# A change to a kernel

A Trainium2 kernel in Tile. Each change is traced through the code before it is run; then its result is given, and at the end why.

## The inputs

From the reference program:

~~~python
kernel_name = 'mk_hybrid_d2_jaxref_r8_b82ba6'
~~~

The reference program's inputs, by name, type and shape:

~~~text
L0_attn_a_x: float32 [4, 512, 256]
L0_attn_a_wq: float32 [256, 3072]
L0_attn_a_wkv_a: float32 [256, 128]
L0_attn_a_kv_norm_w: float32 [64]
L0_attn_a_wkv_b: float32 [64, 4096]
L0_attn_a_wo: float32 [2048, 256]
L0_attn_b_g_norm: float32 [256]
L0_attn_b_Wq: float32 [256, 2048]
L0_attn_b_Wkv: float32 [256, 256]
L0_attn_b_Wout: float32 [2048, 256]
L0_attn_b_g_out: float32 [256]
L0_ffn_weight: float32 [256, 256]
L0_ffn_scale: float32 [256]
L1_attn_a_Wq: float32 [256, 128]
L1_attn_a_Wk: float32 [256, 128]
L1_attn_a_Wv: float32 [256, 256]
L1_attn_a_Wg: float32 [256, 256]
L1_attn_a_Wgk1: float32 [256, 16]
L1_attn_a_Wgk2: float32 [16, 128]
L1_attn_a_bgk2: float32 [128]
L1_attn_a_norm_w: float32 [16]
L1_attn_a_Wo: float32 [256, 256]
L1_attn_b_lora_start_indices: int32 [4]
L1_attn_b_Wq: float32 [256, 256]
L1_attn_b_Aq: float32 [4, 16, 256]
L1_attn_b_Bq: float32 [4, 256, 16]
L1_attn_b_Wk: float32 [256, 256]
L1_attn_b_Ak: float32 [4, 16, 256]
L1_attn_b_Bk: float32 [4, 256, 16]
L1_attn_b_Wv: float32 [256, 256]
L1_attn_b_Av: float32 [4, 16, 256]
L1_attn_b_Bv: float32 [4, 256, 16]
L1_attn_b_Wo: float32 [256, 256]
L1_attn_b_Ao: float32 [4, 16, 256]
L1_attn_b_Bo: float32 [4, 256, 16]
L1_ffn_workspace: float32 [16, 256]
L1_ffn_compete_w: float32 [16, 256]
L1_ffn_compete_b: float32 [16]
L1_ffn_write_w: float32 [256, 256]
L1_ffn_write_b: float32 [256]
L1_ffn_in_proj_w: float32 [768, 256]
L1_ffn_in_proj_b: float32 [768]
L1_ffn_out_proj_w: float32 [256, 256]
L1_ffn_out_proj_b: float32 [256]
L1_ffn_ig_w: float32 [1, 256]
L1_ffn_ig_b: float32 [1]
L1_ffn_norm_pre_w: float32 [256]
L1_ffn_norm_post_w: float32 [256]
~~~

## The kernel

This version passes the check below. Parts that the changes do not touch are left out, as marked.

~~~python
from contextlib import ExitStack, contextmanager
import numpy as np
import concourse.bass as bass
import concourse.tile as tile
from concourse import mybir
from concourse.masks import make_causal_mask, make_identity
F32 = mybir.dt.float32
I32 = mybir.dt.int32
U32 = mybir.dt.uint32
AF = mybir.ActivationFunctionType
ALU = mybir.AluOpType
AX = mybir.AxisListType
P = 128
B = 4
T = 512
D = 256
NI = T // P
NC = D // P
H = 16
class Model:
# ... lines 21 to 36 left out
    def pool(self, name, bufs=1, **kw):
        return self.tc.tile_pool(name=name, bufs=bufs, reuse_waits="tile", **kw)
# ... lines 39 to 42 left out
    def part(self, at, parts, cols):
        t, n = at
        at[1] += cols
        assert at[1] <= t.shape[1]
        return t[:parts, n : n + cols]
    def load(self, pool, name):
        ap = self.a[name]
        rows, cols = ap.shape
        if isinstance(pool, list):
            t = self.part(pool, min(rows, P), max(rows // P, 1) * cols)
            if rows > P:
# ... lines 54 to 56 left out
        elif rows > P:
            t = pool.tile([P, rows // P, cols], F32, name=f"w_{name}", tag=f"w_{name}")
            self.nc.sync.dma_start(out=t, in_=ap.rearrange("(c p) n -> p c n", p=P))
        else:
            t = pool.tile([rows, cols], F32, name=f"w_{name}", tag=f"w_{name}")
# ... lines 62 to 83 left out
    def psum(self, name, **banks):
        with self.pool(name, 1, space=bass.MemoryType.PSUM) as self.pp:
            self.banks = banks
            yield
    @contextmanager
    def norms(self, name, **bufs):
        with self.pool(name, 1) as self.norm:
            self.norm_bufs = bufs
            yield
    def ps(self, tag="acc"):
        return self.pp.tile([P, 512], F32, name=f"ps_{tag}", tag=tag, bufs=self.banks[tag])
    def evac(self, out, in_, scale=None):
        self.n_evac += 1
        if self.n_evac % 2:
            if scale is None:
# ... lines 99 to 101 left out
        elif scale is None:
# ... lines 103 to 105 left out
    def rpow(self, out, in_, mul, eps, tmp, wide=None):
# ... lines 107 to 113 left out
        if wide is None:
# ... lines 115 to 122 left out
    def moments(self, src):
        nc = self.nc
        st = self.small.tile([P, NI, 6], F32, name="ln_st", tag="ln_st")
        mv = self.small.tile([P, NI, 2], F32, name="ln_mv", tag="ln_mv")
        for i in range(NI):
            nc.vector.bn_stats(out=st[:, i, :], in_=src[:, i, :])
            nc.vector.bn_aggr(out=mv[:, i, :], in_=st[:, i, :])
# ... lines 130 to 132 left out
    def layernorm(self, dst, src, by_scalar=False):
        nc = self.nc
        mv, rstd = self.moments(src)
        if by_scalar:
            off = self.small.tile([P, NI], F32, name="ln_off", tag="ln_off")
            nc.vector.scalar_tensor_tensor(off, mv[:, :, 0], -1.0, rstd, op0=ALU.mult, op1=ALU.mult)
            for i in range(NI):
                nc.scalar.activation(
                    dst[:, i, :], src[:, i, :], AF.Identity, bias=off[:, i : i + 1], scale=rstd[:, i : i + 1]
                )
            return mv, rstd
        for i in range(NI):
            nc.vector.tensor_scalar(
                dst[:, i, :], src[:, i, :], mv[:, i, 0:1], rstd[:, i : i + 1],
                op0=ALU.subtract, op1=ALU.mult,
            )
    def turned(self, src, dst, copy=None):
        pt = self.two()
        for c in range(NC):
            for i in range(NI):
                self.nc.tensor.transpose(pt[:, c, i * P : (i + 1) * P], src[:, i, c * P : (c + 1) * P], self.ident)
        (copy or self.nc.scalar.copy)(dst, pt)
    def norm_tiles(self, pool=None):
        xn = self.norm.tile([P, NI, D], F32, name="xn", tag="xn", bufs=self.norm_bufs["xn"])
        if pool:
            return xn, pool.tile([P, NC, T], F32, name="own_xt", tag="own_xt")
        return xn, self.norm.tile([P, NC, T], F32, name="xt", tag="xt", bufs=self.norm_bufs["xt"])
    def normed(self, b, pool=None, by_scalar=False):
        xn, xt = self.norm_tiles(pool)
        self.layernorm(xn, self.x[b], by_scalar)
        self.turned(xn, xt)
        return xt
    def mm(self, out, pairs):
# ... lines 166 to 173 stand in the diff
        return self.pp.tile([P, 2, T], F32, name="ps_two", tag="two", bufs=self.banks["two"])
    def st(self):
        return self.pp.tile([P, 2, T], F32, name="ps_st", tag="st", bufs=self.banks["st"])
    def masked(self, sc, n, nmax):
        self.nc.vector.tensor_tensor_reduce(
            out=sc[:, :n], in0=sc[:, :n], in1=self.mask[:, T - n :], scale=-1.0, scalar=3.0e38,
            op0=ALU.add, op1=ALU.min, accum_out=nmax,
        )
    SWAP = [(m + 16) % 32 for m in range(32)]
    def mla(self, shared, woven):
        nc, tc = self.nc, self.tc
        scale = (128 + 64) ** -0.5
        R = 64
        NG = H // 2
        with self.pool("mla_w", 1) as wp, self.pool("mla_2", 2) as p2:
# ... lines 189 to 215 left out
            def fold_out(g0):
                if g0 == 0:
                    folded["wy"] = p2.tile([P, NG, D], F32, name="wy", tag="wy", bufs=1)
# ... lines 219 to 224 left out
            def rope(dst, pa, mul):
                t1 = p2.tile([P, T], F32, name="rope1", tag="rope1", bufs=1)
                t2 = p2.tile([P, T], F32, name="rope2", tag="rope2", bufs=1)
                nc.vector.scalar_tensor_tensor(t1, pa, mul, cos, op0=ALU.mult, op1=ALU.mult)
                nc.vector.scalar_tensor_tensor(t2, pa, mul, sin, op0=ALU.mult, op1=ALU.mult)
                t3 = p2.tile([P, T], F32, name="rope3", tag="rope3", bufs=1)
# ... lines 231 to 236 left out
            def prepare(b, part):
                s = seqs[b]
                if part == 0:
                    s.xt = self.normed(b, p2)
                elif part == 1:
                    pk = self.ps()
                    for i in range(NI):
                        self.mm(
                            pk[:, i * R : (i + 1) * R],
                            [(s.xt[:, c, i * P : (i + 1) * P], wkv[:, c, :]) for c in range(NC)],
                        )
                    s.kv = p2.tile([P, NI, 2, R], F32, name="kv", tag="kv")
                    nc.vector.tensor_copy(s.kv[:, :, 0, :], pk[:, : NI * R].rearrange("p (i r) -> p i r", r=R))
                    sq = p2.tile([P, NI, R], F32, name="kvsq", tag="kvsq")
                    nc.vector.tensor_tensor(sq, s.kv[:, :, 0, :], s.kv[:, :, 0, :], op=ALU.mult)
                    rs = self.small.tile([P, NI], F32, name="kvrs", tag="kvrs")
                    nc.vector.tensor_reduce(rs, sq, axis=AX.X, op=ALU.add)
                    self.rpow(rs, rs, 1.0 / R, 1e-6, self.tmps())
                    for i in range(NI):
                        nc.vector.tensor_scalar_mul(s.kv[:, i, 0, :], s.kv[:, i, 0, :], rs[:, i : i + 1])
                    nc.gpsimd.tensor_copy(s.kv[:, :, 1, :], s.kv[:, :, 0, :])
                elif part == 2:
                    pa = self.ps()
                    self.mm(pa, [(kpa[:, c, :], s.xt[:, c, :]) for c in range(NC)])
                    s.kpe = p2.tile([P, T], F32, name="kpe", tag="kpe")
                    rope(s.kpe, pa, scale)
                elif part == 3:
                    pt = self.ps()
                    for i in range(NI):
                        nc.tensor.transpose(
                            pt[:, i * P : (i + 1) * P], s.kv[:, i, :, :].rearrange("p k r -> p (k r)"), self.ident
                        )
                    s.kvt = p2.tile([P, T], F32, name="kvt", tag="kvt")
                    nc.vector.tensor_scalar(s.kvt, pt, nw, scale, op0=ALU.mult, op1=ALU.mult)
            def queries(b, g):
                cols = slice(g * P, (g + 1) * P)
# ... lines 273 to 281 left out
            def scores(b, g, i):
# ... lines 283 to 285 left out
                rows = slice(i * P, n)
                sc = self.two()
                for q, key, first in ((qx, s.kvt, True), (qy, s.kpe, False)):
                    for k in range(2):
                        r = slice(k * R, (k + 1) * R)
                        nc.tensor.matmul(sc[:, k, :n], lhsT=q[r, rows], rhs=key[r, :n], start=first, stop=not first)
# ... lines 292 to 294 left out
                pr = p2.tile([P, 2, T], F32, name="prob", tag="prob", bufs=4)
# ... lines 296 to 307 left out
            def turn(b, g, i, pr):
# ... lines 309 to 312 left out
                for k in range(2):
                    for j in range(i + 1):
                        keys = slice(j * P, (j + 1) * P)
# ... lines 316 to 319 left out
            def values(b, g):
                s, prt = seqs[b], prts.pop((b, g))
                if g == 0:
                    s.ot = p2.tile([P, NG, T], F32, name="ot", tag="ot", bufs=1)
                po = self.ps()
                for j in range(NI):
                    for k in range(2):
                        nc.tensor.matmul(
                            po[k * R : (k + 1) * R, j * P :], lhsT=s.kv[:, j, 0, :], rhs=prt[:, k, j, j * P :],
                            start=j == 0, stop=j == NI - 1,
                        )
                self.evac(s.ot[:, g, :], po)
            def output(b, i):
                py = self.ps()
                ot, wy = seqs[b].ot, folded["wy"]
                self.mm(py[:, :D], [(ot[:, g, i * P : (i + 1) * P], wy[:, g, :]) for g in range(NG)])
                nc.vector.tensor_tensor(self.x[b][:, i, :], self.x[b][:, i, :], py[:, :D], op=ALU.add)
            for part in range(4):
                prepare(0, part)
# ... lines 339 to 344 left out
            for n in range(len(steps) + LAG + 4):
                if n < len(steps):
# ... lines 347 to 356 left out
                    if b + 1 < B and i in (1, 3) and g in (4, 5):
                        prepare(b + 1, (g - 4) * 2 + (i == 3))
# ... lines 359 to 363 left out
                for late in range(2):
                    m = n - LAG - 2 - late
                    if 0 <= m < len(steps) and steps[m][1:] == (NG - 1, NI - 1):
                        output(steps[m][0], 2 * late)
                        output(steps[m][0], 2 * late + 1)
                if n in woven:
                    next(woven[n], None)
    def ffn_steps(self, b, pause=True):
        nc = self.nc
        w, s = self.ffn_w, self.ffn_s
        eps = 1e-7
        xn, xt = self.norm_tiles()
        self.layernorm(xn, self.x[b])
        p2 = self.norm
        if pause:
            yield
        self.turned(xn, xt)
        yield
        py = self.two().rearrange("p a (i d) -> p (a i) d", d=D)
        for i in range(NI):
            self.mm(py[:, i, :], [(xt[:, c, i * P : (i + 1) * P], w[:, c, :]) for c in range(NC)])
        y = p2.tile([P, NI, D], F32, name="fy", tag="fy")
        ss = self.small.tile([P, NI], F32, name="f_ss", tag="f_ss")
        nc.vector.tensor_tensor(y, py, s.unsqueeze(1).to_broadcast([P, NI, D]), op=ALU.mult)
        for i in range(NI):
            sq = p2.tile([P, D], F32, name="fsq", tag="fsq")
            nc.scalar.activation(sq, y[:, i, :], AF.Square, accum_out=ss[:, i : i + 1])
        n = self.small.tile([P, NI], F32, name="f_n", tag="f_n")
        nc.vector.tensor_scalar_max(ss, ss, 1e-30)
        self.rpow(n, ss, 1.0, 0.0, self.tmps())
        nc.vector.tensor_tensor(n, n, ss, op=ALU.mult)
        v = self.small.tile([P, NI], F32, name="f_v", tag="f_v")
        nc.vector.tensor_scalar_max(v, n, eps)
        f = self.small.tile([P, NI], F32, name="f_f", tag="f_f")
        nc.scalar.activation(f, v, AF.Tanh)
        self.logs()
        nc.vector.tensor_scalar_add(v, v, eps)
        nc.vector.reciprocal(v, v)
        nc.vector.tensor_tensor(f, f, v, op=ALU.mult)
        nc.vector.tensor_tensor(n, n, f, op=ALU.mult)
        nc.vector.tensor_scalar_max(n, n, eps)
        nc.vector.reciprocal(n, n)
        nc.vector.tensor_scalar(n, n, 0.99, 1.0, op0=ALU.mult, op1=ALU.min)
        nc.vector.tensor_tensor(f, f, n, op=ALU.mult)
        for i in range(NI):
            nc.vector.scalar_tensor_tensor(
                self.x[b][:, i, :], y[:, i, :], f[:, i : i + 1], self.x[b][:, i, :], op0=ALU.mult, op1=ALU.add
            )
        yield
# ... lines 413 to 427 left out
        self.xn_first = self.norm.tile([P, NI, D], F32, name="xn", tag="xn", bufs=self.norm_bufs["xn"])
        self.doubly(self.xn_first, 0)
        yield
    def cos_load(self, shared):
        nc = self.nc
        at = shared("s4a")
        w = {"gn": self.load_col(at, "cos_gn"), "go": self.load_row(at, "cos_go", P)}
        w |= {"wkv": self.load(at, "cos_wkv"), "wq": self.load(shared("s16a"), "cos_wq")}
        w["wo"] = self.load(shared("s16b"), "cos_wo")
        w["spread"] = self.part(at, P, P)
# ... lines 438 to 441 left out
    def cos(self, w, woven):
        nc, tc = self.nc, self.tc
        wq, wkv, wo, spread = (w[n] for n in ("wq", "wkv", "wo", "spread"))
        NB = H // 4
        with self.pool("cos_2", 2) as p2:
            def normed(b):
                if b == 0:
                    return self.xn_first
                xn = p2.tile([P, NI, D], F32, name="cxn", tag="cxn", bufs=1)
                self.doubly(xn, b)
                return xn
            def turned(xn):
                xt = p2.tile([P, NC, T], F32, name="own_xt", tag="own_xt")
                def gained(dst, pt):
                    for c in range(NC):
                        nc.vector.tensor_scalar_mul(dst[:, c, :], pt[:, c, :], w["gn"][:, c : c + 1])
                self.turned(xn, xt, gained)
                return xt
            def keys(xt):
# ... lines 461 to 471 left out
                sq = p2.tile([P, NI, P], F32, name="cksq", tag="cksq", bufs=1)
                nc.vector.tensor_tensor(sq, k, k, op=ALU.mult)
                rk = self.small.tile([P, NI], F32, name="crk", tag="crk")
                nc.vector.tensor_reduce(rk, sq, axis=AX.X, op=ALU.add)
# ... lines 476 to 479 left out
            def turn(k):
                pt = self.ps()
# ... lines 482 to 486 left out
            class Batch:
                def __init__(self, n):
                    self.b, self.h0 = n // NB, n % NB * 4
            bs = [Batch(n) for n in range(B * NB)]
            seq = {}
            def project(t, pair):
                if pair == 0:
                    t.q = p2.tile([P, 4, T], F32, name="cq", tag="cq")
                    t.sq = [None, None]
                xt = seq[t.b]["xt"]
                pq = self.two()
                for k in range(2):
                    h = t.h0 + pair * 2 + k
                    self.mm(pq[:, k, :], [(wq[:, c, h * P : (h + 1) * P], xt[:, c, :]) for c in range(NC)])
                sq = t.sq[pair] = p2.tile([P, 2, T], F32, name="csq", tag="csq")
                nc.scalar.activation(sq, pq, AF.Square)
                nc.vector.tensor_copy(t.q[:, pair * 2 : pair * 2 + 2, :], pq)
            def rows(parts):
                pr = self.ps()
# ... lines 506 to 508 left out
            def spread_rows(r, dst):
                for pair in range(2):
                    pb = self.two()
                    for k in range(2):
                        g = slice((pair * 2 + k) * 32, (pair * 2 + k + 1) * 32)
                        nc.tensor.matmul(pb[:, k, :], lhsT=spread[g, :], rhs=r[g, :], start=True, stop=True)
                    part = dst[:, pair * 2 : pair * 2 + 2, :]
                    nc.vector.tensor_tensor(part, part, pb, op=ALU.mult)
            def query_norms(t):
                pr = rows([t.sq[k // 2][:, k % 2, :] for k in range(4)])
                t.rn = p2.tile([P, T], F32, name="crn", tag="crn")
                self.rpow(
                    t.rn, pr, 1.0 / 16, 1e-12 / 4096,
                    [p2.tile([P, T], F32, name=f"crp{k}", tag=f"crp{k}", bufs=1) for k in range(2)],
                )
            def scores(t, k, pair):
                if k == 0 and pair == 0:
                    t.es = p2.tile([P, 4, T], F32, name="es", tag="es")
                    t.o = p2.tile([P, 4, T], F32, name="cot", tag="cot")
                if pair == 0:
# ... lines 529 to 531 left out
                for n in range(2):
                    j = pair * 2 + n
                    self.mm(sc[:, n, :], [(kt[:, j * P : (j + 1) * P], t.q[:, k, :])])
                nc.scalar.activation(t.e[:, pair * 2 : pair * 2 + 2, :], sc, AF.Exp)
            def values(t, k):
                po = self.ps()
                v = seq[t.b]["v"]
                self.mm(po, [(v[:, j, :], t.e[:, j, :]) for j in range(NI)])
                nc.vector.tensor_copy(t.o[:, k, :], po)
# ... lines 541 to 543 left out
            def sums(t):
                pr = rows([t.es[:, k, :] for k in range(4)])
                t.rd = p2.tile([P, T], F32, name="crd", tag="crd", bufs=1)
                nc.vector.reciprocal(t.rd, pr)
            ys = {}
            def output(t):
                b = t.b
                py = self.two().rearrange("p a (i d) -> p (a i) d", d=D)
                for i in range(NI):
                    self.mm(py[:, i, :], [(t.o[:, k, i * P : (i + 1) * P], wo[:, t.h0 + k, :]) for k in range(4)])
                if t.h0 == 0:
                    ys[b] = p2.tile([P, NI, D], F32, name="cy", tag="cy", bufs=1)
                    nc.scalar.copy(ys[b], py)
                else:
                    nc.vector.tensor_tensor(ys[b], ys[b], py, op=ALU.add)
                if t.h0 == H - 4:
                    y = ys.pop(b)
                    if b == B - 1:
                        mv, rstd = self.moments(y)
                        for i in range(NI):
                            nc.vector.scalar_tensor_tensor(
                                y[:, i, :], y[:, i, :], mv[:, i, 0:1], w["go"], op0=ALU.subtract, op1=ALU.mult
                            )
                            nc.vector.scalar_tensor_tensor(
                                self.x[b][:, i, :], y[:, i, :], rstd[:, i : i + 1], self.x[b][:, i, :],
                                op0=ALU.mult, op1=ALU.add,
                            )
                        return
                    self.layernorm(y, y)
                    nc.gpsimd.tensor_tensor(y, y, w["go"].unsqueeze(1).to_broadcast([P, NI, D]), op=ALU.mult)
                    nc.gpsimd.tensor_tensor(self.x[b], self.x[b], y, op=ALU.add)
            def enter(b, part):
                if part == 0:
                    seq[b] = {"xn": normed(b)}
                else:
                    s = seq[b]
                    s["xt"] = turned(s["xn"])
                    s["k"], s["v"] = keys(s["xt"])
            if True:
# ... lines 583 to 591 left out
                for n, t in enumerate(bs + [None]):
                    nxt = bs[n + 1] if n + 1 < len(bs) else None
                    prev = bs[n - 1] if n else None
                    for k in range(4):
# ... lines 596 to 598 left out
                        if t and t.b + 1 < B and (n % NB, k) in ((1, 3), (2, 1)):
                            enter(t.b + 1, k == 1)
                        if nxt and k < 2:
                            if n:
                                project(nxt, k)
                            if k == 1 and nxt.h0 == 0:
                                seq[nxt.b]["kt"] = turn(seq[nxt.b]["k"])
                        if prev and k == 1:
                            sums(prev)
                        if nxt and k == 2:
                            query_norms(nxt)
                        if prev and k == 2:
                            spread_rows(prev.rd, prev.o)
                        if nxt and k == 3:
                            spread_rows(nxt.rn, nxt.q)
                        if t:
                            values(t, k)
                        if prev and k == 3:
                            output(prev)
                        if (n, k) in woven:
                            next(woven[n, k], None)
    def gla_load(self, shared):
        at = shared("s4b")
        w = {n: self.load(at, f"gla_{n}") for n in ("g1t", "g2", "rep", "sum", "heads")}
        w |= {n: self.load_col(at, f"gla_{n}") for n in ("bg", "nw")}
        at = shared("s8")
        w |= {n: self.load(at, f"gla_{n}") for n in ("wq", "wk", "wv", "wg", "wo")}
        return w
    def gla_fold(self, w):
# ... lines 628 to 632 left out
        for c in range(NC):
            pz = self.ps()
            self.mm(pz[:, :P], [(g1[:, c * P : (c + 1) * P], w["g2"])])
            self.evac(w["wz"][:, c, :], pz[:, :P])
    def gla_stage(self, w):
# ... lines 638 to 641 left out
        DV, NB = 16, 4
# ... lines 643 to 645 left out
        def proj(out, w, xt, cols=slice(0, P)):
            self.mm(out, [(w[:, c, cols], xt[:, c, :]) for c in range(NC)])
        def tiles(place):
            def tile(name, n):
                if isinstance(place, list):
                    t = self.part(place, P, n * T)
                else:
                    bufs = 1 if name in ("gz", "gaz") else 2
                    t = place.tile([P, n * T], F32, name=name, tag=name, bufs=bufs)
                return t.rearrange("p (n t) -> p n t", t=T) if n > 1 else t
            return tile
        def prepare(b, part, place):
# ... lines 658 to 663 stand in the diff
                z, az = tile("gz", 1), tile("gaz", 1)
                nc.scalar.activation(z, pz, AF.Identity, bias=bg)
                nc.scalar.activation(az, z, AF.Abs)
                nc.scalar.activation(az, az, AF.Exp, scale=-1.0)
                nc.scalar.activation(az, az, AF.Ln, bias=1.0)
                nc.vector.scalar_tensor_tensor(z, z, 0.0, az, op0=ALU.min, op1=ALU.subtract)
                s.dec = tile("gdec", 1)
                nc.scalar.activation(s.dec, z, AF.Exp, scale=1.0 / 16)
            elif part == 2:
                pv = self.two()
                for c in range(NC):
                    proj(pv[:, c, :], wv, s.xt, slice(c * P, (c + 1) * P))
                s.v = tile("gv", NC)
                nc.scalar.copy(s.v, pv)
            else:
                if part == 3:
                    s.qk = tile("gqk", 2)
                n = part - 3
                pq = self.two()[:, 0, :]
                proj(pq, (wq, wk)[n], s.xt)
                nc.scalar.copy(s.qk[:, n, :], pq)
        def run(order, extra, p2, p3):
            def gate(b):
                s = seqs[b]
                pg = self.two()
                for c in range(NC):
                    proj(pg[:, c, :], wg, s.xt, slice(c * P, (c + 1) * P))
                s.g = p2.tile([P, NC, T], F32, name="gg", tag="gg")
                nc.scalar.activation(s.g, pg, AF.Sigmoid)
                self.logs()
                nc.vector.tensor_tensor(s.g, s.g, pg, op=ALU.mult)
            def states(b, n, pair):
# ... lines 696 to 699 left out
                pv = self.st()
                for m in range(2):
                    r = pair * 2 + m
                    g = slice(r * 32, (r + 1) * 32)
                    nc.tensor.matmul(pv[:, m, :], lhsT=rep[g, odd, :], rhs=s.v[g, c, :], start=True, stop=True)
                nc.vector.tensor_tensor(pv, pv, k, op=ALU.mult)
                st = p3.tile([P, 2, T], F32, name="gs", tag="gs", bufs=3)
                for m in range(2):
                    nc.vector.tensor_tensor_scan(
# ... lines 709 to 715 stand in the diff
                c, odd = n // 2, n % 2
                if odd == 0:
                    s.po = s.po if c else []
                    s.po.append(self.ps())
                for r in range(4):
                    nc.tensor.matmul(
                        s.po[c][r * 32 : (r + 1) * 32, :], lhsT=summ[:, odd, :], rhs=qs[r // 2][:, r % 2, :],
                        start=odd == 0, stop=odd == 1,
                    )
                if odd:
                    if c == 0:
# ... lines 727 to 732 stand in the diff
            def output(b, part):
                s = seqs[b]
                if part == 0:
                    pr = self.ps()
                    self.mm(pr, [(w["heads"], s.sq[:, c, :]) for c in range(NC)])
                    s.rs = p2.tile([P, T], F32, name="grs", tag="grs", bufs=1)
                    a, t = [p2.tile([P, T], F32, name=f"grp{k}", tag=f"grp{k}", bufs=1) for k in range(2)]
                    nc.vector.tensor_scalar(a, pr, 1.0 / DV, 1e-5, op0=ALU.mult, op1=ALU.add)
                    nc.scalar.activation(s.rs, a, AF.Ln)
                    nc.scalar.activation(s.rs, s.rs, AF.Exp, scale=-0.5)
                    eng = nc.vector if b == order[-1] else nc.gpsimd
                    eng.tensor_tensor(t, a, s.rs, op=ALU.mult)
                    eng.tensor_tensor(t, t, s.rs, op=ALU.mult)
                    eng.tensor_scalar(t, t, -0.5, 1.5, op0=ALU.mult, op1=ALU.add)
                    eng.tensor_tensor(s.rs, s.rs, t, op=ALU.mult)
                    nc.vector.tensor_tensor(s.o, s.o, s.rs.unsqueeze(1).to_broadcast([P, NC, T]), op=ALU.mult)
                else:
                    self.project_add(b, s.o, wo)
            held = None
            steps = [(k, m) for k in range(len(order)) for m in range(NB)]
            for n, (k, m) in enumerate(steps):
                b = order[k]
# ... lines 755 to 778 stand in the diff
        py = self.two().rearrange("p a (i d) -> p (a i) d", d=D)
        for i in range(NI):
            self.mm(py[:, i, :], [(ot[:, c, i * P : (i + 1) * P], wo[:, c, :]) for c in range(NC)])
        self.nc.vector.tensor_tensor(self.x[b], self.x[b], py, op=ALU.add)
    def ws_load(self, pool):
        nc = self.nc
        w = {n: self.load(pool, f"ws_{n}") for n in ("cw", "ww")}
# ... lines 786 to 790 left out
        nc.vector.tensor_tensor(w["slots"], w["slots"], w["wb"], op=ALU.add)
        nc.vector.tensor_scalar_mul(w["ob"], w["ob"], 0.25)
        return w
    def ws_fold(self, w, pool, once):
# ... lines 795 to 802 left out
        for out, left, right in (("kq", "wk", "wq"), ("vo", "wv", "wo")):
            w[out] = tile([P, 4, NC, D], out)
            for e in range(NC):
                pw = self.two()
                for c in range(NC):
                    for m in range(2):
                        r = slice(m * 64, m * 64 + 64)
                        nc.tensor.matmul(
                            pw[:, m, c * D : (c + 1) * D], lhsT=w[left][r, e, c * P : (c + 1) * P],
                            rhs=w[right][r, e, :], start=True, stop=True,
                        )
# ... lines 814 to 820 stand in the diff
                for c in range(NC):
                    for m in range(2):
                        r, at = slice(m * 64, m * 64 + 64), ((n * NC + c) * 2 + e) * 2
                        nc.tensor.matmul(
                            pu[:, m, at : at + 2], lhsT=w[wn][r, e, c * P : (c + 1) * P], rhs=bias[r, e, :],
                            start=True, stop=True,
                        )
        for n, name in enumerate(("kb", "qb")):
            w[name] = tile([P, NC, 4], name)
            src = pu[:, :, n * 8 : n * 8 + 8].rearrange("p m (c e k) -> p m c e k", c=NC, k=2)[:, :, :, :, n]
            for m in range(2):
                nc.vector.tensor_copy(w[name].rearrange("p c (e m) -> p m c e", m=2)[:, m], src[:, m])
        yield
        pb = self.two()
        for h in range(4):
# ... lines 836 to 841 stand in the diff
        with self.pool("ws_1", 1) as p1, self.pool("ws_2", 2) as p2:
            tile = lambda shape, name: p1.tile(shape, F32, name=f"ws_{name}", tag=f"ws_{name}")
            shapes = {"xf": [P, NI, D], "xt": [P, NC, T], "by": [R, T + 8]}
            large = {n: [tile(shapes[n], f"{n}{b}") for b in range(B)] for n in order}
            xf, xt = large["xf"], large["xt"]
            ls, marked, ex, sel = large["by"]
            LOW, HIGH = -3.0e38, 3.0e38
            nc.vector.memset(ls[:, T:], LOW)
            norm = tile([P, NI, R], "norm")
            wide = norm.rearrange("p i (b s) -> p i b s", s=32)
            ms, rms = tile([P, NI, B], "ms"), tile([P, B, NI], "rms")
            kept = {"slots": w["slots"]}
            ats = [tile([P, NI, 4, 32], f"at{b}") for b in range(B)]
            for at in ats:
                nc.gpsimd.memset(at, 0.0)
            def turned(b):
                pt = self.two()
                for c in range(NC):
                    for i in range(NI):
                        nc.tensor.transpose(
                            pt[:, c, i * P : (i + 1) * P], xf[b][:, i, c * P : (c + 1) * P], self.ident
                        )
                nc.scalar.copy(xt[b][:, 0, :], pt[:, 0, :])
                nc.vector.tensor_copy(xt[b][:, 1, :], pt[:, 1, :])
            def picked(first):
                pl, pn = self.ps("acc"), self.ps("acc")
                def norms():
                    for i in range(NI):
                        nc.tensor.matmul(
                            pn[:, i * P : (i + 1) * P], lhsT=norm[:, i, :], rhs=self.ident, start=True, stop=True
# ... lines 872 to 883 left out
                self.keep(3)
# ... lines 885 to 899 left out
            def gathered(sm):
                pt = self.ps("acc")
# ... lines 902 to 905 left out
                pg = self.ps("acc")
                for i in range(NI):
                    for b in range(B):
                        rows = slice(b * 32, (b + 1) * 32)
                        nc.tensor.matmul(
                            pg[rows, :D], lhsT=selt[:, i, rows], rhs=xf[b][:, i, :],
# ... lines 912 to 916 left out
            def flipped(src, name, rows=32):
                pt = self.ps("acc")
                for c in range(NC):
                    nc.tensor.transpose(pt[:, c * R : (c + 1) * R], src[:, c * P : (c + 1) * P], self.ident)
                dst = tile([P, NC, B * rows], name)
                nc.scalar.copy(
                    dst.rearrange("p c (b s) -> p (c b) s", s=rows),
                    pt[:, : NC * R].rearrange("p (c s) -> p c s", s=32)[:, :, :rows],
                )
                return dst
            def written(got, rnd):
                gt = flipped(got, "gt")
                pw = self.ps("acc")
                self.mm(pw[:, :D], [(gt[:, c, :], w["ww"][:, c, :]) for c in range(NC)])
                new, junk = tile([R, D], "new"), tile([R, D], "junk")
                nc.vector.tensor_tensor(new, pw[:, :D], kept["slots"], op=ALU.add)
# ... lines 933 to 937 left out
                    kept["slots"] = tile([R, D], "slotb")
                    nc.gpsimd.tensor_tensor(kept["slots"], new, w["wb"], op=ALU.add)
                self.keep(2)
                return flipped(new, "st", S)
            N = B * S
            def folded(st):
                pf, pc = self.two(), self.ps("acc")
                kst = tile([P, NC, 4, N], "kst")
                for k in range(NC):
                    nc.vector.tensor_tensor(
                        kst[:, k], st[:, k, :].unsqueeze(1).to_broadcast([P, 4, N]),
                        w["kb"][:, k, :].unsqueeze(2).to_broadcast([P, 4, N]), op=ALU.mult,
                    )
                for c in range(NC):
                    for h in range(4):
                        self.mm(
                            pf[:, c, h * 2 * N : (h + 1) * 2 * N].rearrange("p (n s) -> p n s", n=2),
                            [
                                (
                                    w["kq"][:, h, k, c * P : (c + 1) * P],
                                    st[:, k, :].unsqueeze(1).to_broadcast([P, 2, N]),
# ... lines 959 to 971 left out
            def outputs(st):
                pv = self.ps("acc").rearrange("p (b d) -> p b d", d=D)
                for b in range(B // 2):
                    for k in range(NC):
                        for h in range(4):
                            nc.tensor.matmul(
                                pv[h * 32 : (h + 1) * 32, b, :], lhsT=st[:, k, b * 32 : (b + 1) * 32],
# ... lines 979 to 983 left out
            def attend(b, wqk, cst):
                ps = self.ps("acc").rearrange("p (i h s) -> p i h s", i=NI, h=4)
                slots, side = slice(b * S, (b + 1) * S), slice(b % 2 * S, b % 2 * S + S)
                both = slice(b // 2 * 2 * S, (b // 2 + 1) * 2 * S)
                for i in range(NI):
                    for c in range(NC):
                        nc.tensor.matmul(
                            ps[:, i], lhsT=xt[b][:, c, i * P : (i + 1) * P], rhs=wqk[:, c, :, both],
                            start=c == 0, stop=c == NC - 1,
                        )
                ps = ps[:, :, :, side]
                mx = p2.tile([P, NI * 4], F32, name="ws_mx", tag="ws_mx")
                nc.vector.tensor_tensor(
                    ats[b][:, :, :, side], ps, cst[:, :, slots].unsqueeze(1).to_broadcast([P, NI, 4, S]), op=ALU.add
                )
                at = ats[b].rearrange("p i h s -> p (i h) s")[:, :, side]
                nc.vector.tensor_reduce(mx, at, axis=AX.X, op=ALU.max)
                nc.vector.tensor_tensor(at, at, mx.unsqueeze(2).to_broadcast([P, NI * 4, S]), op=ALU.subtract)
                nc.scalar.activation(at, at, AF.Exp, scale=1.0 / 8)
                nc.vector.tensor_reduce(mx, at, axis=AX.X, op=ALU.add)
                nc.vector.reciprocal(mx, mx)
                nc.gpsimd.tensor_tensor(at, at, mx.unsqueeze(2).to_broadcast([P, NI * 4, S]), op=ALU.mult)
            atts = {}
            def turn(b):
                pt = self.ps("acc")
# ... lines 1009 to 1034 left out
            if True:
                for b in range(B):
                    mv, rstd = self.layernorm(xf[b], self.x[b], True)
                    nc.vector.tensor_tensor(ms[:, :, b], mv[:, :, 1], rstd, op=ALU.mult)
                    nc.vector.tensor_tensor(ms[:, :, b], ms[:, :, b], rstd, op=ALU.mult)
                    turned(b)
                flat = ms.rearrange("p i b -> p (i b)")
                self.rpow(
                    flat, flat, 1.0, 1e-6, [tile([P, NI * B], f"rp{k}") for k in range(2)],
                    norm.rearrange("p i (b s) -> p (i b) s", s=32),
                )
                for rnd in range(2):
                    st = written(gathered(picked(rnd == 0)), rnd)
                    wqk, cst = folded(st)
                    vo = None
                    for n in range(B + 5):
                        if n < B:
                            attend(n, wqk, cst)
                        if n == 1:
                            vo = outputs(st)
# ... lines 1055 to 1058 left out
                        if 0 <= n - 5 < B and rnd == 0:
                            if n > 5:
                                self.keep(2)
                            turned(n - 5)
    ONE = 16
    def lora_load(self, wp, shared):
        nc = self.nc
        st = wp.tile([P, 4], I32, name="lo_st", tag="lo_st")
# ... lines 1067 to 1072 left out
        nc.vector.tensor_copy(stf, st)
# ... lines 1074 to 1102 left out
    def lora_steps(self, w, order, tiles, p2):
# ... lines 1104 to 1110 left out
        for n, b in enumerate(order):
# ... lines 1112 to 1115 left out
        def adapted(s, n):
            am = p2.tile([P, D], F32, name=f"lo_am{n}", tag=f"lo_am{n}", bufs=1)
# ... lines 1118 to 1124 left out
        def norm(s):
            xn, s.xt = self.norm_tiles()
            self.layernorm(xn, self.x[s.b])
            s.wqk = adapted(s, "qk")
            pt = self.two()
            for c in range(NC):
                for i in range(NI):
                    nc.tensor.transpose(pt[:, c, i * P : (i + 1) * P], xn[:, i, c * P : (c + 1) * P], self.ident)
            nc.scalar.copy(s.xt, pt)
            s.qk = p2.tile([P, 2, G, T], F32, name="lo_t", tag="lo_t")
        def project(s, i):
            cols = slice(i * P, (i + 1) * P)
# ... lines 1137 to 1140 left out
            t = [p2.tile([P, 2, 2, H, 8], F32, name=f"lo_r{m}", tag=f"lo_r{m}", bufs=1) for m in range(2)]
# ... lines 1142 to 1159 left out
        def prepare(s, part):
            if part == 0:
                norm(s)
            elif part == 1:
                s.wvo = adapted(s, "vo")
            elif part < 7:
                if part < 6:
                    project(s, part - 2)
                if part > 2:
                    turn(s, part - 3)
        def scored(keys, rows, left, right):
            scs = [self.two() for _ in range(2)]
            for k in range(4):
                r = slice(k * 32, (k + 1) * 32)
                nc.tensor.matmul(
                    scs[k // 2][:, k % 2, : keys], lhsT=left[r, rows], rhs=right[r], start=True, stop=True
                )
            return scs
        def maxima(s, g, m):
# ... lines 1179 to 1181 left out
            scs = scored(n, slice(i * P, n), s.qk[:, 0, g, :], s.qk[:, 1, g, :n])
            for pair, sc in enumerate(scs):
                for k in range(2):
                    at = (pair * 2 + k) * 32 + ONE
                    self.masked(sc[:, k, :], n, nm[:, i, at : at + 1])
# ... lines 1187 to 1192 left out
        def weights(s, g, j):
            n = T - j * P
            ex = s.ex[g, j] = p2.tile([P, 4, n], F32, name=f"lo_ex{j}", tag=f"lo_ex{j}", bufs=1 + (j == 0))
            scs = scored(n, slice(j * P, (j + 1) * P), s.qk[:, 1, g, :], s.qm[:, j * P :])
            for pair, sc in enumerate(scs):
                hs = slice(pair * 2, pair * 2 + 2)
# ... lines 1199 to 1203 left out
        def values(s, g):
            po = self.two()[:, 0, :]
            for j in range(NI):
                for k in range(4):
                    nc.tensor.matmul(
                        po[k * 32 : (k + 1) * 32, j * P :], lhsT=s.v[:, j, g * 4 + k, :], rhs=s.ex[g, j][:, k, :],
# ... lines 1210 to 1212 left out
            nc.scalar.copy(s.og, po)
        def divided(s, g):
            if g == 0:
                s.on = p2.tile([P, NI, H, DK], F32, name="lo_on", tag="lo_on", bufs=1)
# ... lines 1217 to 1226 left out
        def output(s, part):
            if part == 0:
                pt = self.two()
                on = s.on.rearrange("p i h d -> p i (h d)")
                for c in range(NC):
                    for i in range(NI):
                        nc.tensor.transpose(pt[:, c, i * P : (i + 1) * P], on[:, i, c * P : (c + 1) * P], self.ident)
                s.ot = p2.tile([P, NC, T], F32, name="lo_ot", tag="lo_ot", bufs=1)
                nc.scalar.copy(s.ot, pt)
            else:
                py = self.two().rearrange("p a (i d) -> p (a i) d", d=D)
                for i in range(NI):
                    self.mm(
                        py[:, i, :], [(s.ot[:, c, i * P : (i + 1) * P], s.wvo[:, c, D:]) for c in range(NC)]
                    )
                nc.vector.tensor_tensor(self.x[s.b], self.x[s.b], py, op=ALU.add)
        for part in range(7):
            prepare(seqs[0], part)
            yield
        for m in range(NI):
            maxima(*todo[0], m)
            yield
        lowered(*todo[0])
        at = (2, 5, 6, 7, 8, 9, 10)
        for n in range(len(todo) + 2):
            s, g = todo[n] if n < len(todo) else (None, None)
            nxt = todo[n + 1] if n + 1 < len(todo) else None
            prev = todo[n - 1] if 0 < n <= len(todo) else None
            last = todo[n - 2] if n > 1 else None
            for m in range(NI):
                if nxt:
                    maxima(*nxt, m)
                if prev and m == 0:
                    values(*prev)
                if s:
                    weights(s, g, m)
                    if s is not seqs[-1] and g * NI + m in at:
                        prepare(seqs[seqs.index(s) + 1], at.index(g * NI + m))
                if prev and m == 1:
                    divided(*prev)
                if prev and prev[1] == G - 1 and m == 3:
                    output(prev[0], 0)
                if last and last[1] == G - 1 and m == 0:
                    output(last[0], 1)
                yield
            if nxt:
                lowered(*nxt)
# ... lines 1274 to 1278 left out
def emit(tc, aps):
    with ExitStack() as ctx:
# ... lines 1281 to 1284 left out
        with m.norms("norm_1", xn=1, xt=1), ExitStack() as stack:
            sa = stack.enter_context(pool("shared_a"))
            with m.psum("ps_1", two=3, acc=2):
                def shared(tag):
                    kb = int(tag.strip("sab"))
                    t = (sa if kb == 16 else sb).tile([P, kb * 256], F32, name=tag, tag=tag)
                    return [t, 0]
                ffn = [m.ffn_steps(b) for b in range(B)]
                woven = {32 * (b + 1) + n: ffn[b] for b in range(B - 1) for n in (6, 10, 14)}
                m.mla(shared, woven | {116: m.cos_first()})
# ... lines 1295 to 1301 stand in the diff
                    m.gla_fold(gla)
                    yield
                    place = shared("s16a")
                    for part in (0, 1, 3, 4, 2):
# ... lines 1306 to 1313 stand in the diff
            with m.psum("ps_g", st=2, two=1, acc=2), pool("gla_w") as gp, pool("gla_3", 2) as g3, pool(
# ... lines 1315 to 1321 stand in the diff
            tiles = m.lora_tiles(l1)
            with m.psum("ps_2", two=2, acc=4):
                m.ws(ws, ("by", "xt", "xf"))
            with m.psum("ps_3", two=4), m.norms("norm_2", xn=1, xt=2):
                m.lora(lora, tiles)
        with m.psum("ps_4", two=2, acc=4):
            m.ws(ws, ("xf", "xt", "by"))
        m.store()
def layout(inp):
# ... lines 1331 to 1337 left out
    def turned(m):
        return m.reshape(D, -1, 2, 16, 2).transpose(0, 1, 2, 4, 3).reshape(D, -1)
    d["mla_wqa"] = turned(wq[:, :, 128:])
    d["mla_wkv"] = g["wkv_a"][:, :64]
    d["mla_kpa"] = np.tile(turned(g["wkv_a"][:, 64:]), 2)
# ... lines 1343 to 1423 left out
~~~

## The check

Each version is built for the chip and then run in the instruction-level simulator with its race detector on. The run must end, and the outputs must be finite and agree with the reference within bounds. A version can fail by a data race, a semaphore race, a deadlock, NaN or inf, wrong values, a read of memory that it has not written, or a refusal by the build. The simulator fills memory that was never written with NaN and refuses most reads of bytes that still belong to an earlier tile. Tile gives a tile its slot at its first write; tiles of one tag take their slots in the order in which the code first writes them, while other ready work may be reordered; a deadlock over slots is found when the kernel is built.

## Change 1, to the kernel above

~~~diff
--- before.py
+++ after.py
@@ -166,8 +166,8 @@
         n = len(pairs)
         for k, (l, r) in enumerate(pairs):
             self.nc.tensor.matmul(out, lhsT=l, rhs=r, start=k == 0, stop=k == n - 1)
-    def keep(self, n):
-        t = self.ps("acc")
+    def keep(self, n, t=None):
+        t = self.ps("acc") if t is None else t
         for _ in range(n):
             self.nc.tensor.matmul(t, lhsT=self.ident, rhs=self.mask, start=True, stop=True)
     def two(self):
@@ -658,6 +658,12 @@
             s, tile = seqs[b], tiles(place)
             if part == 0:
                 s.xt = self.normed(b, None if isinstance(place, list) else place, True)
+            elif part == "norm":
+                s.xn = self.norm.tile([P, NI, D], F32, name="xn", tag="xn", bufs=self.norm_bufs["xn"])
+                self.layernorm(s.xn, self.x[b], True)
+            elif part == "turned":
+                s.xt = place.tile([P, NC, T], F32, name="own_xt", tag="own_xt")
+                self.turned(s.xn, s.xt)
             elif part == 1:
                 pz = self.ps()
                 proj(pz, w["wz"], s.xt)
@@ -709,7 +715,8 @@
                         st[:, m, :], s.dec, pv[:, m, :], 0.0, op0=ALU.mult, op1=ALU.add
                     )
                 sq = p3.tile([P, 2, T], F32, name="gqs", tag="gqs", bufs=4)
-                nc.gpsimd.tensor_tensor(sq, st, q, op=ALU.mult)
+                end = (b, n, pair) == (order[-1], NB - 1, 1)
+                (nc.vector if end else nc.gpsimd).tensor_tensor(sq, st, q, op=ALU.mult)
                 return sq
             def reads(b, n, qs):
                 s = seqs[b]
@@ -727,6 +734,9 @@
                         s.sq = p2.tile([P, NC, T], F32, name="gsq", tag="gsq", bufs=1)
                         s.o = p2.tile([P, NC, T], F32, name="go", tag="go", bufs=1)
                     nc.scalar.activation(s.sq[:, c, :], s.po[c], AF.Square)
+                    if b == order[-1]:
+                        nc.vector.tensor_tensor(s.o[:, c, :], s.po[c], s.g[:, c, :], op=ALU.mult)
+                        return
                     nc.scalar.activation(s.o[:, c, :], s.po[c], AF.Copy)
                     if c:
                         nc.gpsimd.tensor_tensor(s.o, s.o, s.g, op=ALU.mult)
@@ -755,24 +765,29 @@
                 nxt = order[k + 1] if k + 1 < len(order) else None
                 prev = order[k - 1] if k else None
                 qs = [states(b, m, 0)]
-                if m == 0:
-                    gate(b)
-                elif nxt is not None:
-                    prepare(nxt, {1: 1, 2: 2, 3: 4}[m], p2)
+                if nxt is not None:
+                    prepare(nxt, {0: "turned", 1: 1, 2: 2, 3: 4}[m], p2)
                 if m == 1 and prev is not None:
                     output(prev, 0)
                 qs.append(states(b, m, 1))
                 for g in extra.get(n, ()):
                     next(g, None)
-                if nxt is not None and m in (0, 2):
-                    prepare(nxt, {0: 0, 2: 3}[m], p2)
-                if m == 3 and prev is not None:
-                    output(prev, 1)
+                if m == 0:
+                    gate(b)
+                if nxt is not None and m == 2:
+                    prepare(nxt, 3, p2)
+                if m == 3:
+                    if prev is not None and nxt is not None:
+                        output(prev, 1)
+                    if k + 2 < len(order):
+                        prepare(order[k + 2], "norm", p2)
                 if held:
                     reads(*held)
                 held = b, m, qs
             reads(*held)
             output(order[-1], 0)
+            output(order[-2], 1)
+            self.keep(4, self.st()[:, 0, :])
             output(order[-1], 1)
         return prepare, run
     def project_add(self, b, ot, wo):
@@ -814,7 +829,6 @@
                 dst = w[out][:, 2 * e : 2 * e + 2].rearrange("p h c d -> p h (c d)")
                 nc.scalar.copy(dst, pw)
                 yield
-        yield
         pu = self.two()
         for n, wn in enumerate(("wk", "wq")):
             for e in range(NC):
@@ -836,6 +850,8 @@
             m, e, rows = h % 2, h // 2, slice(h * 32, h * 32 + 32)
             r = slice(m * 64, m * 64 + 64)
             nc.tensor.matmul(pb[rows, m, :D], lhsT=bv[r, e, :], rhs=w["wo"][r, e, :], start=True, stop=True)
+        for h in range(4):
+            m, rows = h % 2, slice(h * 32, h * 32 + 32)
             nc.vector.tensor_tensor(w["ob"][rows], w["ob"][rows], pb[rows, m, :D], op=ALU.add)
     def ws(self, w, order):
         nc, S, R = self.nc, 16, P
@@ -1295,7 +1311,7 @@
                 cos = m.cos_load(shared)
                 gla = m.gla_load(shared)
                 woven = {(0, k): ffn[B - 1] for k in range(3)}
-                ffn = [m.ffn_steps(b, b < B - 1) for b in range(B)]
+                ffn = [m.ffn_steps(b) for b in range(B)]
                 woven |= {(4 * b + 5, k): ffn[b] for b in range(B - 1) for k in (1, 2, 3)}
                 prepare, run = m.gla_stage(gla)
                 def first():
@@ -1306,8 +1322,10 @@
                         prepare(0, part, place)
                         if part != 3:
                             yield
+                    prepare(1, "norm", None)
+                    yield
                 g = first()
-                woven |= {at: g for at in ((15, 0), (15, 1), (15, 3), (16, 1), (16, 2))}
+                woven |= {at: g for at in ((15, 0), (15, 1), (15, 3), (16, 1), (16, 2), (16, 3))}
                 m.cos(cos, woven)
             wp = ctx.enter_context(pool("late_w", side="right"))
             ws = m.ws_load(wp)
@@ -1315,7 +1333,7 @@
                 "gla_2", 2
             ) as g2:
                 fold = m.ws_fold(ws, wp, gp)
-                extra = {n: [ffn[B - 1]] for n in (1, 2)} | {n: [fold] for n in (3, 4, 5, 6, 7, 9, 10)}
+                extra = {n: [ffn[B - 1]] for n in (1, 3, 5)} | {n: [fold] for n in (6, 9, 10, 13, 14, 15)}
                 run(range(B), extra, g2, g3)
         lora = m.lora_load(wp, [shared("s8"), shared("s4a"), shared("s4b")])
         with pool("lora_1", side="right") as l1:
~~~

### Trace

1. Hunks in diff order.
   - `keep` takes an optional tile `t`, a PSUM target other than tag `acc`.
   - `prepare` gains `"norm"` (norm pool tag `xn`, one slot) and `"turned"` (tag `own_xt` in the given pool).
   - `states`: the last `gqs` product moves to the Vector engine.
   - `reads`: the last sequence forms `s.o[:, c, :]` from `s.po[c]` and `s.g` on the Vector engine, then returns.
   - `run`: `"turned"` at m=0, `gate` later in m=0, `"norm"` two sequences ahead at m=3. The `output(prev, 1)` of the last trip moves to the tail, with `keep(4, self.st()[:, 0, :])` after it.
   - `ws_fold`: one bare `yield` removed; the `pb` loop is split in two.
   - `emit`: `ffn` always pauses, `first` has one more step at (16,3), and `extra` has new keys.

2. `keep`. Existing calls pass only `n`, so `t is None` gives the old tile. The new call passes `[:, 0, :]` of a `[P, 2, T]` fp32 tile: 512 columns, one bank. `masked` slices `self.mask[:, T - n :]` for n up to 512, so the mask is 512 wide, and the matmul is [128,128] by [128,512]. Every call has `start=True`, and nobody reads the tile. Tag `st` exists in `ps_g`. Banks there: st 2x2, two 1x2, acc 2, eight in all.

3. Generator `first`. Yields: after the fold, after parts 0, 1, 4, 2, then after `prepare(1, "norm", None)`, six in all. Woven entries: (15,0), (15,1), (15,3), (16,1), (16,2), (16,3), six. The cos loop reaches n=16 through `bs + [None]` and k=3 through `range(4)`, so the sixth runs. `tiles(None)` only builds a closure, and `"norm"` never calls it. `self.x[1]` was finished by `ffn[1]` at (9,3). `s.xn` therefore exists before `run` reads it.

4. FFN generator of sequence 3. With the pause it needs three resumptions: layernorm, transpose, the rest. `extra` gives n = 1, 3, 5. The cos generators for b = 0..2 have k = 1, 2, 3 and already paused. Is `x[3]` final when `"norm"` for it runs? That is k=1, m=3, n=7, after n=5. Its input from cos is complete at (16,3).

5. Tag `xn`, one slot. Order of first writes and readers:
   - xn(0) at (15,1), transposed in the same call.
   - xn(1) at (16,3), read by `"turned"` at n=0.
   - The FFN's xn at n=1, read at n=3 in the `extra` loop.
   - xn(2) at n=3, after the `extra` loop in that trip, read at n=4.
   - xn(3) at n=7, read at n=8.

   For k=2 the test `k + 2 < len(order)` is 4 < 4, false. Each tile's last reader precedes the next first write in the code, so no wait points forward. The norm pool stays open around both PSUM pools, so xn(1) survives the switch.

6. Tag `xt`, one slot: sequence 0 keeps its `xt` there, and `gate(0)` reads it at n=0. The FFN writes the next one at n=3. Tag `own_xt`, two slots: xt(1) n=0, xt(2) n=4, xt(3) n=8. `gate(1)` at n=4 reads xt(1) after xt(2) was written, but in the other slot, and xt(3) takes the first slot only at n=8.

7. `gate` after the states. `s.g` is first needed by `reads(b, 1)`, two trips later, in the last sequence, and by `reads(b, 3)`, four trips later, in the others. `gg` has two slots: `gate(k+1)` comes before `reads(k, 3)` in one trip, and those two tiles use both slots. g(k+2) comes four trips later. Tag `two` has one slot; transpose, FFN, fold and gate each fill and empty their tile within one call.

8. The `end` product: `(3, 3, 1)` is met once, at n=15. `st` and `q` were operands of a GPSIMD instruction, which cannot be PSUM (the Trainium skill, PSUM page), so both are in SBUF. The Vector engine may read them.

9. `reads` for b=3. `s.po[c]` is the only PSUM input of the Vector product, which is legal. ACT's Square and this product read the same bank. The PSUM page says even two reads from two engines collide. Both go through tracked tiles with automatic bank-level dependencies, so they are serialized. Columns c=0 and c=1 of `s.o` are both written (n=14 and the tail) before `output(3, 0)` scales them. The `return` skips only the Copy and the GPSIMD product, which the new line replaces.

10. Tag `go`, one slot. go(3) is first written in `reads(3, 1)` at n=14. go(2) is still read by `output(order[-2], 1)`, now at the tail. Is this a cycle? The write of go(3) waits for the projection matmuls of sequence 2. These need go(2), scaled at n=13, `wo`, and the `two` slot. The last `two` tiles before it are the fold's at n=14 and n=15, which read only workspace weights and biases. So the projection depends on nothing of sequence 3.

11. A tighter form of that question: `output(3, 0)` stands before it and takes an `acc` tile. `acc` has two slots, held by po(3)[0] and po(3)[1]. The release of po(3)[0] needs the product into go(3), which needs the projection of sequence 2. In strict code order on TensorE, the `heads` matmul would stand in front of that projection and close a ring. The order is likely not strict: ready work may be reordered, and first writes within one tag keep code order. The projection uses tag `two` and `heads` uses `acc`, so no tag rule puts `heads` first. The projection is ready and can be scheduled first; then go(3), po(3)[0] and `pr` follow. The graph is acyclic, though this relies on the scheduler passing over a slot-blocked instruction.

12. Other one-slot tiles there: gsq(3) is written at n=14, after `output(2, 0)` at n=13 read gsq(2). `grs` and `grp` turn over between `output(2, 0)` and `output(3, 0)` in order. The `st` tile for `keep` follows the last states, whose readers stand earlier.

13. Which projections run? k=1 does 0, k=2 does 1, and the tail does 2 and 3: each once. `"norm"` of sequence b reads `x[b]` before its own projection adds to it.

14. `ws_fold`. Printed yields: four in the loop, formerly one bare, then one before `pb`. Seven resumptions ended the old form; six end the new. Keys 6, 9, 10, 13, 14, 15 are six, distinct from 1, 3, 5, and all below 16 steps. In the split `pb` loop, all four matmuls write disjoint quadrant and bank pairs; the adds recompute `m` and `rows` and read exactly those regions.

15. Weighing. Uses of `xn`, step counts, operands and values close. The riskiest access is the first write of go(3) ahead of the last read of go(2), together with the `acc` slot behind it. It is closed by `py = self.two()` in the projection, which depends on neither `acc` nor go(3). What doubt remains is a slot deadlock at build; the forecast is that the version passes.

Verdict before the run: it passes the check (chance of passing: 82 in 100).

### Result

The version deadlocked.

~~~text
DeadlockException: Deadlock detected!
Tile s4b_8638 (needed by I-8646, InstDMACopy from kernel.py::56) is waiting for a slot of tag 's4b' (without tag= or offset=, a tile's tag is its name) of pool 'shared_b' (bufs=1); all of that tag's slots are held by s4b_4521.
Tile s8_8636 (needed by I-8641, InstDMACopy from kernel.py::56) is waiting for a slot of tag 's8' (without tag= or offset=, a tile's tag is its name) of pool 'shared_b' (bufs=1); all of that tag's slots are held by s8_4529.
Tile go_8550 (needed by I-8552, InstTensorTensor from kernel.py::738) is waiting for a slot of tag 'go' (without tag= or offset=, a tile's tag is its name) of pool 'gla_2' (bufs=1); all of that tag's slots are held by go_8387.
Tile ps_acc_8591 (needed by I-8592, InstMatmult from kernel.py::168) is waiting for a slot of tag 'acc' of pool 'ps_g' (bufs=2); all of that tag's slots are held by ps_acc_8499, ps_acc_8580.
If the tiles on a line above must be live at the same time, raise bufs= for their tag or give some of them another tag.
  line 1439, in kernel: nc = build(arrays)
  line 1433, in build: with tile.TileContext(nc, schedule_with_timeline_sim=True) as tc:
~~~

## Trying a fix

The message shows two waits: the Vector product I-8552 (line 738) needs the one `go` slot, held by go_8387, and the heads matmul I-8592 needs an `acc` slot, held by ps_acc_8499 and ps_acc_8580, the two `s.po` tiles of sequence 3. The first of these is released only after I-8552. go_8387 is `s.o` of sequence 2, whose last reader is the tail's `output(order[-2], 1)`, written after `output(order[-1], 0)`. Step 11 names this ring but trusts the scheduler to pass over the blocked heads matmul; it did not. Moving that projection later set it off. The `s4b` and `s8` lines are followers. A repair must keep the product from waiting on go_8387. Reordering the tail alone leaves `pb`'s `two` tile, whose Vector adds follow I-8552 in the code, ahead of the projection; a second `go` buffer costs space. Writing the product over `s.g` needs neither.

~~~diff
--- before.py
+++ after.py
@@ -733,5 +733,5 @@
                     if c == 0:
                         s.sq = p2.tile([P, NC, T], F32, name="gsq", tag="gsq", bufs=1)
-                        s.o = p2.tile([P, NC, T], F32, name="go", tag="go", bufs=1)
+                        s.o = s.g if b == order[-1] else p2.tile([P, NC, T], F32, name="go", tag="go", bufs=1)
                     nc.scalar.activation(s.sq[:, c, :], s.po[c], AF.Square)
                     if b == order[-1]:
~~~

The last sequence takes no `go` slot, so I-8552 needs only `s.po[0]` and the gate; it then frees an `acc` slot for the heads matmul, and the delayed projection follows. Each half of `s.g` is read and written by one product at identical addresses, and nobody reads the old gate afterwards. Both `gg` slots suffice, since no later gate exists, and no space is added. What remains is a fault behind this one, perhaps around the `st` tile of `keep`. Chance of passing: 86 in 100.

The patched version passed the check.

The run confirms that with no `go` slot for the last sequence the version passes; it was not run on a chip. It does not test the `pb` route. The patch cures the fault and adds no order; it gives up only the separate gate tile, whose slot is now held until the projection in `output(order[-1], 1)` has read it. The message lists four waits, not two; the two named are those that form the ring. "A repair must keep the product from waiting" is false: it may wait if the projection comes before the heads matmul's request and can finish.

## Why change 1 failed

A tile's first write may wait for the old tile's last reader only if neither that reader nor the work that the scheduler keeps ahead of it needs a slot which is freed only after that write. Here the reader itself takes no `acc` tile, but the heads matmul written ahead of it does. This is slot order, settled at build. Before the change, `output(prev, 1)` at m=3 of the last sequence stood ahead of `output(order[-1], 0)`, the first request for a third `acc` tile, so one `go` slot was enough.

On a chip. The build stops while the instructions are being ordered, so no program exists and nothing reaches a chip.

The trace in hindsight. Step 11 went wrong. It found the exact ring, "In strict code order on TensorE, the `heads` matmul would stand in front of that projection and close a ring", then dismissed it with "The projection is ready and can be scheduled first". That turned "may be reordered" into a promise that blocked work is passed over. Printed code shows `output(order[-1], 0)` before `output(order[-2], 1)`, `acc=2`, and `bufs=1` on `go`, which, with strict code order on TensorE, was enough to weigh the ring as the main forecast.

Step 10 also claimed too much: "So the projection depends on nothing of sequence 3." It looked at what the earlier `two` tiles read, not at what empties them. The projection's `two` slot was last taken by `pb` at n=15, whose Vector adds into `w["ob"]` stand in the code after the product for c=0. No run shows that this route was taken.

Step 15 repeated the same assumption in ranking the risk as closed. The trace named no second fault, and the patched version met none.

To carry over. When a change moves the last reader of a one-slot tile later, list every slot request written between the next tile's first write and that reader. If one of them needs a slot that is freed only after that first write, and the reader needs its result or its slot or may be kept behind it on an engine, make a deadlock the main forecast instead of relying on the scheduler to pass the blocked instruction.
